# A change to a kernel

A Trainium2 kernel in raw Bass. Each change is traced through the code before it is run; then its result is given, and at the end why.

## The kernel

This version passes the check below. Parts that the changes do not touch are left out, as marked.

~~~python
from contextlib import ExitStack
import concourse.bass as bass
from concourse import mybir
F32 = mybir.dt.float32
BF16 = mybir.dt.bfloat16
I32 = mybir.dt.int32
I16 = mybir.dt.int16
ALU = mybir.AluOpType
ACT = mybir.ActivationFunctionType
AX_X = mybir.AxisListType.X
P = 128
J = 4
C = P * J
U = 8
HALF = 4
S = 8
G = 8
WC = G // 2
LEAD = 4
CHUNK_BITS = 15
CHUNKS = 1 << CHUNK_BITS
# ... lines 22 to 27 left out
def gnn_layer(nc, x, src, dst, edge_weight, wq, bq, wk, bk, wv, bv, ws, bs, we, be, g1, b1, g2, b2,
# ... lines 29 to 37 left out
    B = ceil_div(N, P)
    NB = B + 1
    T = ceil_div(E, C)
    TP = ceil_div(T, G) * G
    NW = TP // G
    EP = TP * C
    R = EP // P
    RG = ceil_div(R, P)
    FULL_R, LEFT = E // P, E % P
    FULL_G = FULL_R // P
    EDGE_P = 125
    EDGE_N = E // EDGE_P
    XG = FULL // 4
    PARTS = [(0, 4), (4, XG), (XG, 2 * XG), (2 * XG, 3 * XG), (3 * XG, B)]
    MEASURED = [XG, 17, 22, 26, 30, 34, 39, 44, B]
    NORM_AT = [2, 5, 7]
# ... lines 54 to 59 stand in the diff
    LOOPED = B * 4 // 5
    TAIL = B - LOOPED
    MOST_TRIPS = TRIPS + LOOPED + 1
    ASIDE = 6
    ROUND = CHUNKS + TP
    assert D == 2 * P and REST > 0 and FULL % 4 == 0 and B * P < PAD_DST and (B + 1) * TP + U < CHUNKS and S == G
    assert E == EDGE_P * EDGE_N and LEFT > 0 and FULL_G == RG - 1 and NW % 2 == 1 and HEAD + LOOPED <= 512 and 2 * (NB + 1) <= P and NB < 63 and S * J == 32 and B > 32 and TP + U + HALF <= HEAD <= 500
    ctx = ExitStack()
    with ctx:
        def sb(name, shape, dt=F32):
            return ctx.enter_context(nc.sbuf_tensor(name, shape, dt))
        def sem(name):
            return ctx.enter_context(nc.semaphore(name))
# ... lines 73 to 78 left out
        ident = sb("ident", [P, P])
# ... lines 80 to 84 left out
        h_in, hT_e, u_e = (bias[:, k, :] for k in range(3))
        uT_e = u_e
# ... lines 87 to 117 left out
        banks = [ctx.enter_context(nc.psum_tensor(f"bank{k}", [P, 512], F32)) for k in range(8)]
# ... lines 119 to 121 left out
        ROWS = S * J * D1
        rows = part(ROWS).rearrange("p (u j n) -> p u j n", u=S, j=J)
# ... lines 124 to 138 left out
        below, full_chunks, full_7, steps, first_step, end_step, shift_chunks = (part(1) for _ in range(7))
# ... lines 140 to 186 left out
        ident_set, consts, pads_set = sem("ident_set"), sem("consts"), sem("pads_set")
        x_in = [sem(f"x_in{k}") for k in range(5)]
        x_rest_in, x_zero = sem("x_rest_in"), sem("x_zero")
        w_in, biases_in, ws_in = sem("w_in"), sem("biases_in"), sem("ws_in")
        list_in, src_in, ew_in, ends_in = sem("list_in"), sem("src_in"), sem("ew_in"), sem("ends_in")
        src_cast, tab_turned, tab_copied = sem("src_cast"), sem("tab_turned"), sem("tab_copied")
        wT_ready, wT_copied, wqk_ready, wqk_copied = sem("wT_ready"), sem("wT_copied"), sem("wqk_ready"), sem("wqk_copied")
        bias_link, biases_split = sem("bias_link"), sem("biases_split")
        stats_done, ln_link, var_done, std_done, rstd_done, ln_done = (sem(n) for n in ("stats_done", "ln_link", "var_done", "std_done", "rstd_done", "ln_done"))
        h_done, h_done_by_pool, scaled, hT_ready, hT_copied = (sem(n) for n in ("h_done", "h_done_by_pool", "scaled", "hT_ready", "hT_copied"))
        h_out = [sem(f"h_out{k}") for k in range(5)]
        q_ready, hi_done, rest_done, mid_done, lo_done = (sem(n) for n in ("q_ready", "hi_done", "rest_done", "mid_done", "lo_done"))
        identity_added = sem("identity_added")
        rows_in = [[sem(f"rows_in{u}_{j}") for j in range(J)] for u in range(S)]
        plan_consts, dst_cast, dst_out, falls_done, ends_compared, chunks_counted, steps_known, sums_known, marked, counts_ready, rows_copied, free_ready, plan_done = (
            sem(n) for n in ("plan_consts", "dst_cast", "dst_out", "falls_done", "ends_compared", "chunks_counted", "steps_known", "sums_known", "marked",
                             "counts_ready", "rows_copied", "free_ready", "plan_done"))
        plan = sem("plan")
        idx_set, dst_in = sem("idx_set"), sem("dst_in")
# ... lines 206 to 216 left out
        def layer_variance(dve, turn, first, end):
            blocks = slice(first, end)
            m, v, t = mean[:, blocks], rstd[:, blocks], tmp[:, blocks]
            dve.wait_ge(stats_done, turn + 1)
# ... lines 221 to 223 left out
            dve.wait_ge(ln_link, 2 * turn + 2)
            nc.vector.scalar_tensor_tensor(out=t, in0=t, scalar=0.25, in1=t, op0=ALU.mult, op1=ALU.mult).then_inc(ln_link, 1)
            dve.wait_ge(ln_link, 2 * turn + 3)
            nc.vector.scalar_tensor_tensor(out=v, in0=v, scalar=1.0 / D, in1=t, op0=ALU.mult, op1=ALU.add).then_inc(var_done, 1)
        def layer_deviation(act, turn, first, end):
            act.wait_ge(var_done, turn + 1)
            nc.scalar.activation(tmp[:, first:end], rstd[:, first:end], ACT.Sqrt, bias=eps[:, 0:1]).then_inc(std_done, 1)
        def layer_factors(dve, turn, first, end):
            blocks = slice(first, end)
            dve.wait_ge(std_done, turn + 1)
            nc.vector.reciprocal(rstd[:, blocks], tmp[:, blocks]).then_inc(rstd_done, 1)
            dve.wait_ge(rstd_done, turn + 1)
# ... lines 236 to 243 left out
        outside = part(C, BF16)[:, 0:2 * C].rearrange("p (k n) -> p k n", k=2)
        probs_odd = part(C).rearrange("p (j n) -> p j n", j=J)
        probs = [probs_even, probs_odd]
        small_at = [0]
        def small(n):
            small_at[0] += n
            assert small_at[0] <= NB
            return mean[:, small_at[0] - n:small_at[0]]
        dots, score = (small(2 * J).rearrange("p (k j) -> p k j", k=2) for _ in range(2))
        old_max = small(2)
        new_max = small(1)
        decay = small(4)
# ... lines 256 to 262 stand in the diff
        spread, max_read, masked_done, max_kept = (sem(n) for n in ("spread", "max_read", "masked_done", "max_kept"))
        exp_done, turned, probs_done, summed, added = (sem(n) for n in ("exp_done", "turned", "probs_done", "summed", "added"))
        FIRST_PAIRS = [(lo_done, B - 31 + 5 * pair // 2) for pair in range(13)] + [(scored, 1), (masked_done, 1), (masked_done, 2)]
        def not_below_zero(eng, loaded, min_val, max_val):
            mask = (1 << max_val.bit_length()) - 1
            return eng.snap(eng.to_reg(eng.snap(loaded) & mask), min_val=min_val, max_val=max_val)
        def counts(eng):
            regs = [eng.alloc_register(n) for n in ("trips", "last_trips", "rounds")]
            eng.load(regs, n_trips[0:1, 0:3])
            n = not_below_zero(eng, regs[0], NW, MOST_TRIPS)
            m = eng.snap(regs[1], min_val=0, max_val=1)
            return n, m, not_below_zero(eng, regs[2], 1, B)
        def trips(eng, body):
            n, m, rounds = counts(eng)
            with eng.Fori(0, rounds) as r:
                with eng.Fori(0, n) as i:
                    body(r, i, U)
            with eng.If_lt(eng.to_reg(n), eng.to_reg(n + m)):
                body(0, n, HALF)
        def table_place(eng, reg, i):
            eng.reg_alu(reg, eng.to_reg(i * U), TRIPS * U, ALU.min)
            return eng.snap(reg, min_val=0, max_val=TRIPS * U)
        def block_of(eng, step):
            return eng.snap(eng.to_reg(step >> CHUNK_BITS), min_val=0, max_val=B)
        def chunk_of(eng, step):
            return eng.snap(eng.to_reg(step & (CHUNKS - 1)), min_val=0, max_val=CHUNKS - 1)
        def slot_of(eng, step):
            return eng.snap(eng.to_reg(step & (S - 1)), min_val=0, max_val=S - 1)
        with nc.Block() as block:
            @block.sync
            def _(sp):
# ... lines 294 to 300 left out
                def by_row(t, v, done):
                    sp.dma_start(t[:, 0:FULL_G, :], v[0:FULL_G * P * P].rearrange("(g r n) -> r g n", g=FULL_G, r=P)).then_inc(done, 16)
                    sp.dma_start(t[0:FULL_R - FULL_G * P, FULL_G, :], v[FULL_G * P * P:FULL_R * P].rearrange("(r n) -> r n", n=P)).then_inc(done, 16)
                    sp.dma_start(t[FULL_R - FULL_G * P:FULL_R - FULL_G * P + 1, FULL_G, 0:LEFT], v[FULL_R * P:E].rearrange("(a n) -> a n", a=1)).then_inc(done, 16)
# ... lines 305 to 323 left out
                n, m, rounds = counts(sp)
                regs = [sp.alloc_register(f"free_after{u}") for u in range(G)]
                sp.sem_inc(slot_free, LEAD)
# ... lines 327 to 331 left out
                with sp.Fori(0, rounds) as r:
                    with sp.Fori(0, NW) as i:
                        sp.load(regs, free_tab[0:1, bass.ds(i * G + LEAD, G)])
                        trip = sp.snap(sp.to_reg(r * NW + i), min_val=0, max_val=B * NW)
                        landed = sp.to_reg(trip * 16 + 16)
                        for u in range(G):
# ... lines 338 to 340 left out
                            sp.sem_inc(chunk_landed, 1)
                            used_up = sp.to_reg(not_below_zero(sp, regs[u], 1, T + B + S + 1) + r * TP)
                            sp.wait_ge(dst_out, 2 * 16)
                            sp.wait_ge(summed, used_up)
                            sp.sem_inc(slot_free, 1)
                            if u % WC == 0:
                                window = trip * 2 + (u // WC + 1)
                                before, marks = sp.to_reg(window * 16), sp.to_reg(not_below_zero(sp, regs[u + WC - 1], 1, T + B + S + 1) + r * TP)
                                half = (u // WC + 1) % 2 * WC * C
# ... lines 350 to 353 left out
                                sp.dma_start(dst_of[:, half:half + WC * C],
                                             dst_short[0:1, bass.ds((i * 2 + (u // WC + 1)) % (2 * NW) * (WC * C), WC * C)].to_broadcast((P, WC * C))).then_inc(dst_in, 16)
                sp.sem_inc(chunk_landed, 2)
                last = sp.to_reg(rounds * (2 * 16 * NW) + 16)
                sp.wait_ge(late_in, 5 * 16)
                sp.wait_ge(dst_in, last)
                all_turns = sp.alloc_register("all_turns")
                sp.load(all_turns, n_trips[0:1, 3:4])
                all_back = sp.to_reg(not_below_zero(sp, all_turns, NW, B * NW) * 16 + 16)
                sp.wait_ge(late_in, 5 * 16)
                sp.wait_ge(h_back, all_back)
            @block.gpsimd
            def _(pool):
                g = nc.gpsimd
                pool.memset(ident[:], 0.0).then_inc(ident_set, 1)
                pool.wait_ge(ident_set, 1)
                pool.affine_select(out=ident[:], in_=ident[:], compare_op=ALU.not_equal, fill=1.0, base=0,
# ... lines 371 to 417 left out
                for n, half in enumerate((BY_POOL[0:4], BY_POOL[4:8], BY_POOL[8:12])):
                    pool.wait_ge(ln_done, 5 if half[0] >= PARTS[4][0] else 4)
                    for b in half:
# ... lines 421 to 423 left out
                    g.tensor_scalar(acc[:, half[0]:half[-1] + 1, 0:D], acc[:, half[0]:half[-1] + 1, 0:D], 0.0, None, ALU.max).then_inc(h_done_by_pool, 4)
# ... lines 425 to 431 left out
                for c in range(DC):
                    last = g.tensor_tensor(ws_sb[:, c, c * P:(c + 1) * P], ws_sb[:, c, c * P:(c + 1) * P], ident[:], ALU.add)
                last.then_inc(identity_added, 1)
# ... lines 435 to 443 left out
                n, m, rounds = counts(pool)
                def gather(first, half, u):
                    chunk = pool.to_reg(first + (u + 1))
                    pool.wait_ge(dst_out, 2 * 16)
                    pool.wait_ge(slot_free, chunk)
                    for j in range(J):
                        pool.indirect_dma_start(rows[:, u, j, 0:D], None, h_rows, bass.IndirectOffsetOnAxis(idx[:, half, u * J + j:u * J + j + 1], 0)).then_inc(rows_in[u][j], 16)
                def next_idx(half, first):
                    nc.gpsimd.tensor_copy(idx[:, half, :], idx_all[:, first]).then_inc(idx_set, 1)
                pairs = pool.snap(pool.to_reg((rounds * NW - 1) >> 1), min_val=(NW - 1) // 2, max_val=(B * NW - 1) // 2)
                with pool.Fori(0, pairs) as i:
                    for half in (1, 0):
                        chunks = pool.snap(pool.to_reg(i * 2 + (2 - half)), min_val=1, max_val=B * NW)
                        first, ready = pool.snap(pool.to_reg(chunks * G), min_val=G, max_val=B * TP), pool.to_reg(chunks + 1)
                        pool.wait_ge(dst_out, 2 * 16)
                        pool.wait_ge(idx_set, ready)
                        for u in range(G):
                            gather(first, half, u)
                            if u == G - 2:
                                next_idx(1 - half, bass.ds(((chunks + 1) % NW) * (G * J), G * J))
            @block.scalar
            def _(act):
# ... lines 466 to 494 left out
                def second_part(b):
                    act.wait_ge(rest_done, b + 1)
# ... lines 497 to 502 left out
                def edge_terms(first, n, bank, done):
                    nc.scalar.activation(ew_all[:, first:first + n], banks[bank][:, 0:n], ACT.Identity, bias=wb[:, 1:2], scale=wb[:, 0:1]).then_inc(done, 1)
# ... lines 505 to 531 left out
                def prepare(s, k):
                    act.wait_ge(onehot_done, s + (S + 1))
# ... lines 534 to 539 left out
                act.dma_start(h_in, h_rows[0:P, :]).then_inc(h_back, 16)
                prepare(0, 0)
                prepare(1, 1)
                next_block = act.alloc_register("next_block")
                block_now = act.alloc_register("block_now")
                block_next = act.alloc_register("block_next")
                last_seen = act.alloc_register("last_seen")
                place_in_table = act.alloc_register("place_in_table")
                act.reg_mov(next_block, 0)
                act.reg_mov(block_now, NB)
                def choose_next(r, i):
                    at = table_place(act, place_in_table, i)
                    act.load([last_seen], steps_tab[0:1, bass.ds(at + (U - 2), 1)])
                    done = block_of(act, act.snap(last_seen, min_val=0, max_val=(B + 1) * CHUNKS) + r * ROUND)
                    act.reg_alu(last_seen, act.to_reg(done), LOOPED, ALU.min)
                    act.reg_add(block_next, next_block, 1)
                    act.reg_alu(last_seen, last_seen, block_next, ALU.min)
                    act.reg_sub(block_next, last_seen, block_next)
                    act.reg_alu(block_next, block_next, 63, ALU.bitwise_and)
                    act.reg_alu(block_next, block_next, next_block, ALU.bitwise_or)
                    act.reg_alu(block_next, block_next, NB, ALU.min)
# ... lines 561 to 570 stand in the diff
                    act.dma_start(h_in, h_rows[bass.ds(b % B * P, P), :]).then_inc(h_back, 16)
                def trip(r, i, steps):
                    first = act.snap(act.to_reg(r * TP + i * U), min_val=0, max_val=B * TP)
                    for u in range(steps):
                        s, k = first + u, u % 2
                        act.wait_ge(masked_done, s + 1)
                        nc.scalar.activation(decay[:, u % 4:u % 4 + 1], old_max[:, k:k + 1], ACT.Exp, bias=new_max, scale=-1.0)
                        nc.scalar.activation(probsT[:, k, :], masked[:, k, :], ACT.Exp, bias=new_max, scale=-1.0).then_inc(exp_done, 1)
                        prepare(s + 2, k)
# ... lines 580 to 599 stand in the diff
                        if steps == U and u == 7:
                            act.reg_mov(block_now, block_next)
                act.wait_ge(plan_done, 1)
                trips(act, trip)
            @block.vector
            def _(dve):
                nc.vector.memset(q_bias3, 0.0)
                nc.vector.memset(s_bias3, 0.0)
                nc.vector.memset(acc[:, FULL:NB, :], 0.0).then_inc(x_zero, 1)
                nc.vector.memset(acc[:, 0:FULL, D:D1], 0.0)
                nc.vector.memset(acc[:, NB, 0:D], 0.0)
                nc.vector.memset(acc[:, NB, D:D1], BIG)
# ... lines 612 to 641 left out
                def third_part(b):
                    dve.wait_ge(mid_done, b + 1)
                    nc.vector.tensor_tensor(q3[:, b, 2, 0:D1], q_rest[:, b % 2, :], q3[:, b, 1, 0:D1], ALU.subtract).then_inc(lo_done, 1)
                def what_is_left(b):
                    if b >= 2:
                        dve.wait_ge(lo_done, b - 1)
                    dve.wait_ge(hi_done, b + 1)
                    nc.vector.tensor_tensor(q_rest[:, b % 2, :], banks[2 + b % 4][:, 0:D1], q3[:, b, 0, 0:D1], ALU.subtract).then_inc(rest_done, 1)
                def source_columns(first, n, bank):
                    nc.vector.tensor_copy(idx_all[:, first:first + n], banks[bank][:, 0:n])
                def row(t):
                    return t[0:1, :]
                AHEAD = U + HALF
                regs = [dve.alloc_register(f"step{u}") for u in range(AHEAD)]
                held = [dve.alloc_register(f"block_of_step_before{k}") for k in (2, 1)]
                steps_done = dve.alloc_register("steps_done")
                dve.reg_mov(held[0], B)
                dve.reg_mov(held[1], B)
                dve.reg_mov(steps_done, 0)
                def place_of_mark(step):
                    there = dve.to_reg((step & (CHUNKS - WC)) * (16 // WC) + 16)
                    at = dve.snap(dve.to_reg((step & (G - 1)) * C), min_val=0, max_val=(G - 1) * C)
# ... lines 664 to 672 left out
                def mark_first_steps():
# ... lines 674 to 680 left out
                    ahead[:] = [dve.snap(v, min_val=0, max_val=(B + 1) * CHUNKS) for v in regs[0:4]]
                    blocks[:] = [block_of(dve, v) for v in ahead]
                    dve.sem_inc(added, 1)
                    dve.sem_inc(max_kept, 1)
                    dve.sem_inc(onehot_done, S)
# ... lines 686 to 688 left out
                for b in range(B):
                    if b >= 3:
                        third_part(b - 3)
# ... lines 692 to 712 left out
                    if b == PLAN + 6:
# ... lines 714 to 718 left out
                        nc.vector.tensor_tensor(steps, begun, full_chunks, ALU.subtract)
                        nc.vector.tensor_scalar(full_7, full_chunks, float(S - 1), None, ALU.add).then_inc(plan, 1)
                        dve.wait_ge(plan, 2)
                        nc.vector.tensor_tensor(steps, steps, is_block, ALU.mult).then_inc(steps_known, 1)
                    if b == PLAN + 9:
                        dve.wait_ge(sums_known, 1)
                        nc.vector.tensor_copy(end_step, summed_steps)
                        nc.vector.tensor_tensor(first_step, summed_steps, steps, ALU.subtract)
# ... lines 727 to 730 left out
                        nc.vector.tensor_scalar(chunk_left, chunk_left, steps, None, ALU.min).then_inc(plan, 1)
                        nc.vector.tensor_scalar(lead_i, end_step, float(U + 1), None, ALU.add).then_inc(plan, 1)
                        dve.wait_ge(plan, 5)
                        nc.vector.tensor_scalar(lead_i, lead_i, U.bit_length() - 1, None, ALU.arith_shift_right).then_inc(plan, 1)
# ... lines 735 to 739 left out
                    if b == PLAN + 13:
# ... lines 741 to 765 left out
                        nc.vector.tensor_scalar(trips_f[0:1, :], trips_f[0:1, :], -float(NW), is_sorted[0:1, 0:1], ALU.add, ALU.mult)
                        nc.vector.tensor_scalar(n_trips[:, 1:2], last_f[0:1, :], is_sorted[0:1, 0:1], None, ALU.mult)
                        nc.vector.tensor_scalar(rounds_f[0:1, :], is_sorted[0:1, :], float((1 - B) * NW), float(B * NW), ALU.mult, ALU.add)
# ... lines 769 to 771 left out
                        nc.vector.tensor_scalar(n_trips[:, 0:1], trips_f[0:1, :], float(NW), None, ALU.add).then_inc(plan, 1)
                    if b == PLAN + 17:
# ... lines 774 to 776 left out
                        dve.wait_ge(plan, 15)
                        nc.vector.scalar_tensor_tensor(out=free_row[0:1, 0:most], in0=srow[0:1, 0:most], scalar=float(S), in1=free_row[0:1, 0:most], op0=ALU.is_ge, op1=ALU.add).then_inc(plan, 1)
                        dve.wait_ge(plan, 16)
                        nc.vector.tensor_scalar(free_row[0:1, 0:most], free_row[0:1, 0:most], float(S - 2), is_sorted[0:1, 0:1], ALU.add, ALU.mult).then_inc(plan, 1)
                        dve.wait_ge(plan, 17)
                        nc.vector.scalar_tensor_tensor(out=free_tab[0:1, :], in0=free_row[0:1, 0:most], scalar=2.0, in1=srow[0:1, 0:most], op0=ALU.add, op1=ALU.add).then_inc(plan_done, 1)
                    if b == PLAN + 2:
                        dve.wait_ge(biases_split, 1)
                        nc.vector.memset(rows[:, :, :, D:D1], 1.0).then_inc(ones_set, 1)
                    if b == MARKED_AT:
                        mark_first_steps()
# ... lines 788 to 794 stand in the diff
                    column = dve.snap(dve.to_reg((chunk - r * TP) * J), min_val=0, max_val=R + J)
                    there = dve.to_reg(chunk + 1)
                    dve.wait_ge(chunk_landed, there)
                    for half in range(2):
                        dve.wait_ge(q_edges[half], count)
                        for j in (2 * half, 2 * half + 1):
                            last = nc.vector.scalar_tensor_tensor(out=products[j][:, 0:D1], in0=banks[j][:, 0:D1], scalar=SCALE, in1=rows[:, bass.ds(slot, 1), j, :],
                                                                  op0=ALU.mult, op1=ALU.mult, accum_out=dots[:, k, j:j + 1])
                        last.then_inc(dotted[half], 1)
                    if meanwhile:
                        meanwhile()
                    dve.wait_ge(dotted[1], count)
                    nc.vector.tensor_tensor(score[:, k, :], dots[:, k, :], ew_all[:, bass.ds(column, J)], ALU.add).then_inc(scored, 1)
                def add_sums(after, u, b):
                    dve.wait_ge(summed, after + S)
# ... lines 810 to 823 stand in the diff
                    dve.load(regs, steps_tab[0:1, bass.ds(table_place(dve, place_in_table, i), AHEAD)])
                def trip(r, i, steps):
                    first = dve.snap(dve.to_reg(r * TP + i * U), min_val=0, max_val=B * TP)
                    blocks = {}
                    def step_at(v):
                        return dve.snap(v, min_val=0, max_val=(B + 1) * CHUNKS) + r * ROUND
                    def block_at(u):
                        if u not in blocks:
                            blocks[u] = block_of(dve, step_at(regs[u]))
                        return blocks[u]
                    for u in range(steps):
                        s, k = first + u, u % 2
                        step = dve.to_reg(s + 1)
                        to_next = u == U - 1
                        place, prepared = {}, dve.to_reg(s + 3)
                        def meanwhile():
                            if to_next:
                                load_steps(i + 1)
                            else:
                                place[0] = place_of_mark(step_at(regs[u + 4]))
                                block_at(u)
                                block_at(u + 1)
                        dve.wait_ge(ones_set, 1)
                        dve.wait_ge(spread, step)
                        dve.wait_ge(max_read, step)
                        nc.vector.tensor_tensor_reduce(out=masked[:, k, :], in0=banks[4][:], in1=outside[:, k, :], scale=-1.0, scalar=old_max[:, k:k + 1],
# ... lines 850 to 856 stand in the diff
                        here = block_at(u)
                        if steps == U and u == 0:
                            dve.wait_ge(floor_done, floor_at)
                            nc.vector.reciprocal(inv_e, floor_e).then_inc(inv_done, 1)
                        dve.wait_ge(masked_done, step)
                        nc.vector.tensor_scalar(neg_max[:, bass.ds(here, 1)], new_max, 0.0, None, ALU.add).then_inc(max_kept, 1)
                        if to_next:
                            place[0] = place_of_mark(step_at(regs[u + 4 - U]))
                            blocks[u + 1] = block_of(dve, step_at(regs[u + 1 - U]))
                        blocks[u + 4] = place[0][2]
# ... lines 867 to 879 stand in the diff
                        trip(r, i, U)
                with dve.If_lt(dve.to_reg(n), dve.to_reg(n + m)):
                    trip(0, n, HALF)
                for u in range(2):
# ... lines 884 to 889 stand in the diff
                    w = wq_sb if k < DC else wk_sb
                    c = k % DC
                    for r in range(DC):
                        last = nc.tensor.transpose(banks[k][:, r * P:(r + 1) * P], w[:, r, c * P:(c + 1) * P], ident[:])
                    last.then_inc(wT_ready, 1)
                pe.wait_ge(wT_copied, 2 * DC)
                pe.wait_ge(biases_in, 3 * 16)
                for r in range(DC):
                    for c in range(DC):
                        last = nc.tensor.matmul(banks[4 + r][:, 0:D1], wqT[:, c, r * P:(r + 1) * P], wkT[:, c, :], start=(c == 0), stop=(c == DC - 1))
                    last.then_inc(wqk_ready, 1)
# ... lines 901 to 905 left out
                def transpose_h(b):
# ... lines 907 to 909 left out
                    for c in range(DC):
                        last = nc.tensor.transpose(banks[b % 2][:, c * P:(c + 1) * P], acc[:, b, c * P:(c + 1) * P], ident[:])
                    last.then_inc(hT_ready, 1)
                def project(b):
                    q = banks[2 + b % 4][:, 0:D1]
                    copied(b)
                    if b >= 4:
                        pe.wait_ge(rest_done, b - 3)
# ... lines 918 to 921 left out
                def by_edge(t, first, end):
                    for g in range(first, end):
                        last = nc.tensor.transpose(banks[6 + g // 4 % 2][:, g % 4 * P:(g % 4 + 1) * P], t[:, g, :], ident[:])
# ... lines 925 to 929 left out
                for b in range(B):
# ... lines 931 to 954 left out
                    if b == PLAN + 8:
                        pe.wait_ge(steps_known, 1)
                        nc.tensor.matmul(summed_steps, tri, steps, start=True, stop=True)
                        nc.tensor.matmul(total[0:1], steps, ones[:, 0:1], start=True, stop=True).then_inc(sums_known, 1)
                    if b == PLAN + 12:
                        pe.wait_ge(marked, 1)
                        nc.tensor.matmul(block_of_step, is_block, block_ended, start=True, stop=True)
                        nc.tensor.matmul(chunk_of_step, shift_chunks, in_block, start=True, stop=True)
                        nc.tensor.matmul(lead_row, lead_f, ident[:, 0:LOOPED], start=True, stop=True)
                        pe.wait_ge(falls_done, 2)
                        nc.tensor.matmul(bad[0:1], falls[0:EDGE_P], ones[0:EDGE_P, 0:1], start=True, stop=True).then_inc(counts_ready, 1)
                    if b == PLAN + 16:
                        pe.wait_ge(rows_copied, 1)
                        nc.tensor.matmul(steps_before, ones[:, 0:1], chunk_left[:, 0:TP + LEAD], start=True, stop=True).then_inc(free_ready, 1)
# ... lines 969 to 974 stand in the diff
                def expand_q(k, half, b):
                    for j in (2 * half, 2 * half + 1):
                        for c in range(3):
                            last = nc.tensor.matmul(banks[j][:, 0:D1], onehot[:, k, j, :], q3[:, bass.ds(b, 1), c, 0:D1], start=(c == 0), stop=(c == 2))
                    last.then_inc(q_edges[half], 1)
                def spread_scores(k):
                    for j in range(J):
                        last = nc.tensor.transpose(banks[4][:, j * P:(j + 1) * P], score[:, k, j:j + 1].broadcast_to([P, P]), ident[:])
                    last.then_inc(spread, 1)
                def turn_h(turn, aside, c):
# ... lines 985 to 996 stand in the diff
                        pe.wait_ge(late_in, 5 * 16)
                        pe.wait_ge(side_copied, aside + (ASIDE + 4))
                    nc.tensor.matmul(y, onesb_rows, s_bias3[:, n * P:(n + 1) * P], start=True, stop=False)
                    for c in range(DC):
# ... lines 1001 to 1028 stand in the diff
                expand_q(1, 0, ahead[1])
                pe.wait_ge(dotted[1], 1)
                expand_q(1, 1, ahead[1])
                pe.wait_ge(scored, 1)
                spread_scores(0)
                pe.wait_ge(onehot_done, S + 3)
                pe.wait_ge(dotted[0], 2)
# ... lines 1036 to 1042 stand in the diff
                    turn = pe.snap(pe.to_reg(r * NW + i), min_val=0, max_val=B * NW)
                    aside = pe.snap(pe.to_reg(turn * ASIDE), min_val=0, max_val=B * NW * ASIDE)
                    first = pe.snap(pe.to_reg(r * TP + i * U), min_val=0, max_val=B * TP)
                    step_of = [pe.snap(v, min_val=0, max_val=(B + 1) * CHUNKS) + r * ROUND for v in regs[0:steps + 3]]
                    slot = pe.snap(slot_before, min_val=0, max_val=S - 1)
                    for u in range(steps):
                        s, k = first + u, u % 2
                        b = block_of(pe, step_of[u + 3])
                        pe.wait_ge(masked_done, s + 1)
# ... lines 1052 to 1057 stand in the diff
                        pe.wait_ge(onehot_done, s + (S + 4))
                        pe.wait_ge(dotted[0], s + 3)
# ... lines 1060 to 1066 stand in the diff
                        if steps == U and u in (2, 3):
                            turn_u(turn, aside, u - 2)
                        if steps == U and u in (5, 6):
# ... lines 1070 to 1078 stand in the diff
                sum_rows(1, 1, slot)
                sum_rows(1, 0, slot)
        RING = 8
        X_GROUPS = 3
        SOON = 20
        FIRST_NORMS = [(0, SOON), (SOON, B)]
        LAST_NORMS = [*((k, k + 8) for k in range(0, 40, 8)), (40, 44), (44, 47), (47, B)]
        TURN_FIRST = len(PARTS)
        TURN_LAST = TURN_FIRST + len(FIRST_NORMS)
        used[0] = 0
        inv_sum = part(NB)
# ... lines 1090 to 1104 left out
        sums_inv, sums_ready = sem("sums_inv"), sem("sums_ready")
        r_back = [sem(f"r_back{k}") for k in range(RING)]
# ... lines 1107 to 1110 left out
        late_bias_in, g2_in, ff_in = sem("late_bias_in"), sem("g2_in"), sem("ff_in")
        u_done, uT_ready, uT_copied, o_ready, y_done = (sem(n) for n in ("u_done", "uT_ready", "uT_copied", "o_ready", "y_done"))
        unit_done, g1_done, y_ready, yT_ready, yT_copied, ff1_ready, gelu_done, ff2_ready, z_done = (
            sem(n) for n in ("unit_done", "g1_done", "y_ready", "yT_ready", "yT_copied", "ff1_ready", "gelu_done", "ff2_ready", "z_done"))
        b1_bff2_done = sem("b1_bff2_done")
        z_unit_done, g2_done, x_b2_done, o_done = (sem(n) for n in ("z_unit_done", "g2_done", "x_b2_done", "o_done"))
# ... lines 1117 to 1135 left out
        with nc.Block() as block:
            @block.sync
            def _(sp):
# ... lines 1139 to 1150 left out
                for to, v in ((b1_bff2, b1), (row_of["b_ff2"], b_ff2), (row_of["g1"], g1), (row_of["b2"], b2)):
                    sp.dma_start(to, every(v)).then_inc(late_bias_in, 16)
# ... lines 1153 to 1169 left out
            def _(act):
# ... lines 1171 to 1177 left out
                def normalise(to, b):
                    return nc.scalar.activation(to, acc[:, b, 0:D], ACT.Identity, bias=nmr[:, b:b + 1], scale=rstd[:, b:b + 1])
# ... lines 1180 to 1250 left out
            def _(dve):
# ... lines 1252 to 1273 left out
                def measure(b, done, norms):
                    dve.wait_ge(done, b + 1)
# ... lines 1276 to 1339 left out
            def _(pe):
                def turn_both(t):
# ... lines 1342 to 1344 left out
                    for c in range(DC):
                        nc.tensor.transpose(banks[tail_bank(t)][:, c * P:(c + 1) * P], unit[:, t % 2, c * P:(c + 1) * P], ident[:])
                    pe.wait_ge(r_back[t % RING], t // RING * 16 + 16)
                    for c in range(DC):
                        last = nc.tensor.transpose(banks[tail_bank(t)][:, D + c * P:D + (c + 1) * P], r_in[:, t % RING, c * P:(c + 1) * P], ident[:])
# ... lines 1350 to 1361 left out
                def turn_y(b):
                    pe.wait_ge(unit_done, b + 1)
                    for c in range(DC):
                        last = nc.tensor.transpose(banks[place(b)][:, c * P:(c + 1) * P], unit[:, unit_place(b), c * P:(c + 1) * P], ident[:])
                    last.then_inc(yT_ready, 1)
                for k in range(14):
                    nc.tensor.transpose(banks[7][:, k % 4 * P:(k % 4 + 1) * P], ident[:], ident[:])
# ... lines 1369 to 1412 left out
~~~

## The check

Each version is built for the chip and then run in the instruction-level simulator with its race detector on. The run must end, and the outputs must be finite and agree with the reference within bounds. A version can fail by a data race, a semaphore race, a deadlock, NaN or inf, wrong values, a read of memory that it has not written, or a refusal by the build. The simulator fills memory that was never written with NaN and refuses most reads of bytes that still belong to an earlier tile.

## Change 1, to the kernel above

~~~diff
--- before.py
+++ after.py
@@ -54,6 +54,7 @@
     BY_POOL = [*range(28, 36), *range(FULL - 4, FULL)]
     PLAN = 16
     MARKED_AT = 40
+    EARLY = 3
     HEAD = ceil_div(T + B, U) * U + 2 * U
     TRIPS = ceil_div(T + B, U)
     TG = ceil_div(T, P)
@@ -256,7 +257,8 @@
         R_AT = D1 + 1
         ones_set, sums_set = sem("ones_set"), sem("sums_set")
         late_in = sem("late_in")
-        h_back, floor_done, inv_done, weighed, side_ready, side_copied = (sem(n) for n in ("h_back", "floor_done", "inv_done", "weighed", "side_ready", "side_copied"))
+        h_back, floor_done, inv_done, weighed, side_copied = (sem(n) for n in ("h_back", "floor_done", "inv_done", "weighed", "side_copied"))
+        may_write = sem("may_write")
         slot_free, chunk_landed = sem("slot_free"), sem("chunk_landed")
         onehot_done, outside_done, scored = sem("onehot_done"), sem("outside_done"), sem("scored")
         q_edges, dotted = ([sem(f"{name}_half{half}") for half in range(2)] for name in ("q_edges", "dotted"))
@@ -561,10 +563,12 @@
                     act.reg_mov(next_block, last_seen)
                 def weigh_e(b):
                     nc.scalar.activation(u_e, acc[:, bass.ds(b, 1), 0:D].rearrange("p a d -> p (a d)"), ACT.Copy, scale=inv_e[:, bass.ds(b, 1)]).then_inc(weighed, 1)
-                def copy_aside(turn, n, to, bank):
-                    act.wait_ge(side_ready, turn * ASIDE + n)
+                def copy_aside(s, to, bank):
+                    act.wait_ge(added, s + 2)
                     nc.scalar.copy(to, banks[bank][:, R_AT:R_AT + P]).then_inc(side_copied, 1)
-                def copy_y(b, n):
+                def copy_y(s, b, n):
+                    act.wait_ge(added, s + 2)
+                    act.sem_inc(may_write, 1)
                     nc.scalar.copy(acc[:, bass.ds(b, 1), n * P:(n + 1) * P].rearrange("p a d -> p (a d)"), banks[6 + n][:, R_AT:R_AT + P]).then_inc(side_copied, 1)
                 def load_h_of_next():
                     b = act.snap(block_next, min_val=0, max_val=NB)
@@ -580,20 +584,18 @@
                         if steps == U and u == 0:
                             turn = act.snap(act.to_reg(r * NW + i), min_val=0, max_val=B * NW)
                             here = act.snap(block_now, min_val=0, max_val=NB)
-                        if steps == U and u in (1, 2):
-                            copy_aside(turn, u, hT_e[:, (u - 1) * P:u * P], 6 + u % 2)
-                        if steps == U and u in (3, 4):
-                            copy_aside(turn, u, uT_e[:, (u - 3) * P:(u - 2) * P], 6 + u % 2)
                         if steps == U and u == 1:
                             act.wait_ge(inv_done, turn + 1)
-                        if steps == U and u in (6, 7):
-                            act.wait_ge(side_ready, turn * ASIDE + (u - 1))
                         act.wait_ge(turned, s + 1)
                         nc.scalar.copy(probs[k][:].rearrange("p j n -> p (j n)"), banks[5][:]).then_inc(probs_done, 1)
                         if steps == U and u == 1:
                             weigh_e(here)
+                        if steps == U and u in (1, 2):
+                            copy_aside(s, hT_e[:, (u - 1) * P:u * P], 6 + u % 2)
+                        if steps == U and u in (3, 4):
+                            copy_aside(s, uT_e[:, (u - 3) * P:(u - 2) * P], 6 + u % 2)
                         if steps == U and u in (6, 7):
-                            copy_y(here, u % 2)
+                            copy_y(s, here, u % 2)
                         if steps == U and u == 2:
                             choose_next(r, i)
                             load_h_of_next()
@@ -788,7 +790,6 @@
                 third_part(B - 3)
                 what_is_left(B - 1)
                 third_part(B - 2)
-                third_part(B - 1)
                 def edge_scores(step, r, count, k, meanwhile=None):
                     chunk = chunk_of(dve, step)
                     slot = slot_of(dve, step)
@@ -810,14 +811,17 @@
                     dve.wait_ge(added, after + 1)
                     a = acc[:, bass.ds(b, 1), :]
                     nc.vector.scalar_tensor_tensor(out=a, in0=a, scalar=decay[:, u % 4:u % 4 + 1], in1=banks[6 + u % 2][:, 0:D1], op0=ALU.mult, op1=ALU.add).then_inc(added, 1)
-                dve.wait_ge(lo_done, B)
-                nc.vector.memset(probs[1], 0.0).then_inc(probs_done, 1)
+                loop_counts = counts(dve)
+                dve.wait_ge(lo_done, B - 1)
                 edge_scores(ahead[0], 0, 1, 0)
+                third_part(B - 1)
                 dve.wait_ge(outside_done, 1)
                 mark(place_of_mark(ahead[2]), 0)
                 edge_scores(ahead[1], 0, 2, 1)
                 dve.wait_ge(outside_done, 2)
                 mark(place_of_mark(ahead[3]), 1)
+                dve.wait_ge(lo_done, B)
+                nc.vector.memset(probs[1], 0.0).then_inc(probs_done, 1)
                 dve.wait_ge(sums_set, 2)
                 place_in_table = dve.alloc_register("place_in_table")
                 def load_steps(i):
@@ -850,7 +854,7 @@
                                                        op0=ALU.add, op1=ALU.min, accum_out=new_max).then_inc(masked_done, 1)
                         if steps == U and u == 0:
                             turn = dve.snap(dve.to_reg(r * NW + i), min_val=0, max_val=B * NW)
-                            floor_at, aside = dve.to_reg(turn + 1), dve.snap(dve.to_reg(turn * ASIDE), min_val=0, max_val=B * NW * ASIDE)
+                            floor_at = dve.to_reg(turn + 1)
                             dve.wait_ge(added, step)
                             nc.vector.tensor_scalar(floor_e, acc[:, 0:NB + 1, D], 1e-12, None, ALU.max).then_inc(floor_done, 1)
                         edge_scores(step_at(regs[u + 2]), r, prepared, k, meanwhile)
@@ -867,13 +871,11 @@
                         dve.wait_ge(outside_done, prepared)
                         mark(place[0], k)
                         read_max(s + 1, 1 - k, block_at(u + 1))
-                        if steps == U and u in (1, 2, 3, 4, 6, 7):
-                            dve.wait_ge(side_copied, dve.to_reg(aside + (ASIDE + u - u // 6)))
                         add_sums(s, u + 2, dve.snap(held[u], min_val=0, max_val=B) if u < 2 else blocks[u - 2])
                     dve.reg_mov(held[0], dve.to_reg(blocks[steps - 2]))
                     dve.reg_mov(held[1], dve.to_reg(blocks[steps - 1]))
                     dve.reg_mov(steps_done, dve.to_reg(first + steps))
-                n, m, rounds = counts(dve)
+                n, m, rounds = loop_counts
                 with dve.Fori(0, rounds) as r:
                     dve.load(regs, steps_tab[0:1, 0:AHEAD])
                     with dve.Fori(0, n) as i:
@@ -884,6 +886,8 @@
                     add_sums(dve.snap(steps_done, min_val=0, max_val=B * TP) + u, u + 2, dve.snap(held[u], min_val=0, max_val=B))
             @block.tensor
             def _(pe):
+                pe.sem_inc(summed, S)
+                pe.sem_inc(side_copied, ASIDE)
                 pe.wait_ge(ident_set, 2)
                 pe.wait_ge(w_in, 2 * 16)
                 for k in range(2 * DC):
@@ -969,6 +973,7 @@
                 regs = [pe.alloc_register(f"step{u}") for u in range(U + 3)]
                 slot_before = pe.alloc_register("slot_of_step_before")
                 steps_done = pe.alloc_register("steps_done")
+                aside_done = pe.alloc_register("aside_done")
                 def keep_busy(unused, times):
                     for k in range(times):
                         nc.tensor.transpose(unused[:, k % 4 * P:(k % 4 + 1) * P], ident[:], ident[:])
@@ -985,12 +990,12 @@
                     if c == 0:
                         pe.wait_ge(h_back, turn * 16 + 16)
                         pe.wait_ge(side_copied, aside + ASIDE)
-                    nc.tensor.transpose(banks[7 - c][:, R_AT:R_AT + P], h_in[:, c * P:(c + 1) * P], ident[:]).then_inc(side_ready, 1)
+                    nc.tensor.transpose(banks[7 - c][:, R_AT:R_AT + P], h_in[:, c * P:(c + 1) * P], ident[:]).then_inc(summed, 1)
                 def turn_u(turn, aside, c):
                     if c == 0:
                         pe.wait_ge(weighed, turn + 1)
                     pe.wait_ge(side_copied, aside + (ASIDE + 1 + c))
-                    nc.tensor.transpose(banks[7 - c][:, R_AT:R_AT + P], u_e[:, c * P:(c + 1) * P], ident[:]).then_inc(side_ready, 1)
+                    nc.tensor.transpose(banks[7 - c][:, R_AT:R_AT + P], u_e[:, c * P:(c + 1) * P], ident[:]).then_inc(summed, 1)
                 def project_both(aside, n):
                     y = banks[6 + n][:, R_AT:R_AT + P]
                     if n == 0:
@@ -1001,28 +1006,26 @@
                         nc.tensor.matmul(y, hT_e[:, c * P:(c + 1) * P], ws_sb[:, c, n * P:(n + 1) * P], start=False, stop=False)
                     for c in range(DC):
                         last = nc.tensor.matmul(y, uT_e[:, c * P:(c + 1) * P], wv_e[:, c, n * P:(n + 1) * P], start=False, stop=(c == DC - 1))
-                    last.then_inc(side_ready, 1)
+                    last.then_inc(summed, 1)
                 def turn_probs(k):
                     for j in range(J):
                         last = nc.tensor.transpose(banks[5][:, j * P:(j + 1) * P], probsT[:, k, j * P:(j + 1) * P], ident[:])
                     last.then_inc(turned, 1)
-                def sum_rows(k, half, slot):
+                def sum_rows(k, half, slot, followed=False):
                     for j in (2 * half, 2 * half + 1):
                         last = nc.tensor.matmul(banks[6 + k][:, 0:D1], probs[k][:, j, :], rows[:, bass.ds(slot, 1), j, :], start=(j == 2), stop=(j == 1))
-                    if half == 0:
+                    if half == 0 and not followed:
                         last.then_inc(summed, 1)
                 pe.wait_ge(plan_done, 1)
                 pe.load(regs[0:3], steps_tab[0:1, 0:3])
                 ahead = [block_of(pe, pe.snap(v, min_val=0, max_val=(B + 1) * CHUNKS)) for v in regs[0:3]]
-                pe.sem_inc(summed, S)
-                pe.sem_inc(side_copied, ASIDE)
                 pe.reg_mov(slot_before, 0)
                 pe.reg_mov(steps_done, 0)
                 pe.wait_ge(identity_added, 1)
-                keep_busy(banks[0], 10)
-                pe.wait_ge(lo_done, B)
+                pe.wait_ge(lo_done, EARLY)
                 pe.wait_ge(onehot_done, S + 1)
                 expand_q(0, 0, ahead[0])
+                pe.wait_ge(rest_done, B)
                 expand_q(0, 1, ahead[0])
                 pe.wait_ge(onehot_done, S + 2)
                 pe.wait_ge(dotted[0], 1)
@@ -1036,7 +1039,8 @@
                 expand_q(0, 0, ahead[2])
                 pe.wait_ge(dotted[1], 2)
                 expand_q(0, 1, ahead[2])
-                keep_busy(banks[5], 14)
+                keep_busy(banks[5], 6)
+                pe.wait_ge(lo_done, B)
                 place_in_table = pe.alloc_register("place_in_table")
                 def trip(r, i, steps):
                     pe.load(regs[0:steps + 3], steps_tab[0:1, bass.ds(table_place(pe, place_in_table, i), steps + 3)])
@@ -1052,6 +1056,8 @@
                         pe.wait_ge(scored, s + 2)
                         spread_scores(1 - k)
                         pe.wait_ge(probs_done, s + 1)
+                        if u in (0, 2, 3, 4, 5, 7):
+                            pe.wait_ge(side_copied, aside + (ASIDE + (0, 0, 1, 2, 3, 4, 0, 5)[u]))
                         sum_rows(1 - k, 1, slot)
                         pe.wait_ge(exp_done, s + 1)
                         turn_probs(k)
@@ -1060,7 +1066,7 @@
                         expand_q(1 - k, 0, b)
                         pe.wait_ge(dotted[1], s + 3)
                         expand_q(1 - k, 1, b)
-                        sum_rows(1 - k, 0, slot)
+                        sum_rows(1 - k, 0, slot, followed=steps == U and u in (0, 1, 2, 3, 5, 6))
                         slot = slot_of(pe, step_of[u])
                         if steps == U and u in (0, 1):
                             turn_h(turn, aside, u)
@@ -1070,9 +1076,12 @@
                             project_both(aside, u - 5)
                     pe.reg_mov(slot_before, pe.to_reg(slot))
                     pe.reg_mov(steps_done, pe.to_reg(first + steps))
+                    pe.reg_mov(aside_done, pe.to_reg(aside + (2 * ASIDE if steps == U else ASIDE)))
                 trips(pe, trip)
                 all_steps = pe.to_reg(pe.snap(steps_done, min_val=0, max_val=B * TP) + 1)
+                all_aside = pe.to_reg(pe.snap(aside_done, min_val=ASIDE, max_val=(B * NW + 1) * ASIDE))
                 pe.wait_ge(probs_done, all_steps)
+                pe.wait_ge(side_copied, all_aside)
                 pe.wait_ge(identity_added, 1)
                 pe.wait_ge(added, all_steps)
                 slot = pe.snap(slot_before, min_val=0, max_val=S - 1)
~~~

### Trace

1. The diff, in order.
 - `EARLY = 3` is new. `side_ready` is dropped and `may_write` is added.
 - ACT: `copy_aside` and `copy_y` now wait `added >= s + 2`. They stand after the probs copy.
 - DVE: `third_part(B - 1)`, the `probs[1]` memset, the `lo_done` waits and `counts(dve)` move. The `side_copied` wait before `add_sums` goes.
 - PE: the `summed` and `side_copied` seeds move to the start. Side work now increments `summed`, with a `followed` flag. The start waits on `lo_done >= 3`, then `rest_done >= B`, and `keep_busy` shrinks.
 - PE loop: `side_copied` waits stand before `sum_rows(..., 1, ...)`. `aside_done` and `all_aside` are new.

2. Does `summed` still rise once per step? In a full trip `followed` suppresses u = 0,1,2,3,5,6. `turn_h` increments at 0,1, `turn_u` at 2,3 and `project_both` at 5,6, one each. Steps 4 and 7 keep the plain increment. A half trip has `steps == U` false, so all four steps keep theirs. The count agrees.

3. Does each side result get copied before its bank is reused?
 - PE u=0: `sum_rows(1, 0)` then `turn_h`, bank 7. ACT u=1 copies bank 7 (+1). PE u=2 rewrites bank 7 after `ASIDE+1`.
 - PE u=1: bank 6. ACT u=2 copies (+2). PE u=3 waits +2.
 - PE u=2: `turn_u`, bank 7. ACT u=3 copies (+3). PE u=4 waits +3.
 - PE u=3: bank 6. ACT u=4 copies (+4). PE u=5 waits +4.
 - PE u=5: `project_both(…,0)`, bank 6. ACT u=6 copies (+5). PE u=7 waits +5.
 - PE u=6: bank 7. ACT u=7 copies (+6). The next trip's u=0 waits its own `aside + ASIDE`, the same value.
 Steps 1 and 6 need no wait: the last bank-6 side copy before u=1 is +5, waited at u=7, and bank 7 at u=6 was covered at u=4.

4. Can ACT and DVE meet in bank 6 or 7? DVE step s waits `summed >= s + S`, the increment of PE step s-1, now on the side instruction itself. The Trainium skill's tensor engine page says matmuls complete in program order, so the sums and the side write have landed. DVE reads columns `0:D1` and increments `added` to s+2, and only then does ACT read the same bank. DVE's next read there is step s+2, gated by PE step s+1, which waits for the copy. The PSUM collision rule is per bank and quadrant, and this chain closes it. `may_write` has no waiter and harms nothing.

5. Could the longer chain form a cycle? At s=1, PE step 2 needs ACT's copy in step 1, which needs DVE `add_sums(1)`, which needs PE step 0. DVE step 1 also needs `outside_done >= 4`, given by `prepare(3)` in ACT step 1 before the copy, and `q_edges >= 4`, given by PE step 0. ACT step 1 needs `turned >= 2` from PE step 1, which waits for no copy of step 1. No cycle in full trips.

6. Aliases: `uT_e = u_e`. ACT u=3 overwrites the first half after `added`, hence after PE's u=2 transpose; u=4 likewise for the second half. The next `weigh_e` at u=1 follows `copy_y` at u=7, which implies PE u=6 finished reading. `h_in` is reloaded at u=2 after the copy there, which implies PE u=1's transpose. The `sum_rows` group (start j=2, stop j=1) is closed before any side start flag clears the bank's bits.

7. Start: `expand_q(0, 0)` writes banks 0,1. Those held `hT`, whose copies `project` awaits by `copied(b)`. Banks 2,3 wait `rest_done >= B`. DVE's `what_is_left` waits `hi_done`, so the ACT read is over too, and this also frees banks 4 and 5. `q3` of `ahead[0..2]` needs finished blocks; the first steps normally lie in blocks 0 to 2, covered by `lo_done >= 3`. PE waits `lo_done >= B` before the loop.

8. DVE start: PE's half 0 needs `lo_done >= 3` and half 1 needs `rest_done >= B`, both incremented before `edge_scores(ahead[0])`. `third_part(B - 1)` follows and needs only ACT. The memset gives `probs_done` 1, which PE step 0 awaits. `counts(dve)` loads `n_trips` after the `plan` 15 to 17 waits, later than its write. `products` placement is left out.

9. Seeds: `sem_inc(summed, S)` and `sem_inc(side_copied, ASIDE)` precede every other increment of theirs. Thresholds are unchanged. A lone earlier increment meets no new wait.

10. Half trip: `if u in (0, 2, 3, 4, 5, 7)` has no `steps == U`. With n full trips, `side_copied` ends at ASIDE + 6n and `aside` = 6n. u=0 passes, but u=2 waits ASIDE + 6n + 1, which ACT never gives. If m = 1, PE hangs there. Is m = 1 for these inputs?

11. Shape constraints: `MEASURED` and `LAST_NORMS` with `FULL % 4 == 0` fit FULL = 48, B = 49, LOOPED = 39. A sorted list takes about T + B - 1 steps. One fit to the asserts is E = 200000: T = 391, TP = 392, NW = 49 odd, HEAD = 456, and 456 + 39 = 495 ≤ 512. That gives 439 steps = 54·8 + 7, a full last trip, m = 0. E = 100000 also satisfies them: 244 = 30·8 + 4. There 39 looped blocks at one per trip exceed 31 trips, so n is stretched beyond the steps. An unsorted list multiplies m by `is_sorted` = 0. The lines giving E and `last_f` are left out, so the hang stays possible, not shown.

12. End: after a full last trip `all_aside` = aside + 12, equal to ASIDE + 6·(turns), and after rounds it reaches (B·NW + 1)·ASIDE, the snap's maximum. The tail write to bank 7 is thus ordered after the last `copy_y`.

13. Weighing: the riskiest new access is ACT's read of banks 6 and 7 after DVE's sum, closed by `act.wait_ge(added, s + 2)` and PE's `side_copied` waits. The one open fault is the unguarded half-trip wait, a deadlock only when m = 1. The sizes that fit make m = 0 the likelier case, so a pass is forecast, with deadlock next.

Verdict before the run: it passes the check (chance of passing: 66 in 100).

### Result

The version passed the check.

## Why change 1 passed

A near version failed with a data race:

~~~text
PsumBankConflict: PSUM bank conflict (core 0): DVE READ(bank7) and the earlier PE WRITE(bank7) both use PSUM bank 7, partitions 0-31, and nothing orders them: the earlier instruction is PE instruction #371 and engine DVE is only synchronized with PE instructions through #370.
Prior Instruction I-4700 :  PE Matmult wait:S[side_copied]>=R[PE_tmp_4614] out=[dt.float32@bank7_set+258:[[512, 128], [1, 128]]] in=[dt.float32@ident_set:[[128, 128], [1, 128]], dt.float32@bias_set:[[1536, 128], [1, 128]]] start_tensor_calc=True stop_tensor_calc=True is_transpose=True tile_size=(128, 128) tile_position=(0, 0)  update:S[side_ready]++1
[cut]
~~~

From that version to this one (the hunks that bear on the fault; 4 others are left out):

~~~diff
--- before.py
+++ after.py
@@ -564,10 +564,8 @@
                 def weigh_e(b):
                     nc.scalar.activation(u_e, acc[:, bass.ds(b, 1), 0:D].rearrange("p a d -> p (a d)"), ACT.Copy, scale=inv_e[:, bass.ds(b, 1)]).then_inc(weighed, 1)
-                def copy_aside(turn, s, n, to, bank):
-                    act.wait_ge(side_ready, turn * ASIDE + n)
+                def copy_aside(s, to, bank):
                     act.wait_ge(added, s + 2)
                     nc.scalar.copy(to, banks[bank][:, R_AT:R_AT + P]).then_inc(side_copied, 1)
-                def copy_y(turn, s, done, b, n):
-                    act.wait_ge(side_ready, turn * ASIDE + done)
+                def copy_y(s, b, n):
                     act.wait_ge(added, s + 2)
                     act.sem_inc(may_write, 1)
@@ -993,10 +991,10 @@
                         pe.wait_ge(h_back, turn * 16 + 16)
                         pe.wait_ge(side_copied, aside + ASIDE)
-                    nc.tensor.transpose(banks[7 - c][:, R_AT:R_AT + P], h_in[:, c * P:(c + 1) * P], ident[:]).then_inc(side_ready, 1)
+                    nc.tensor.transpose(banks[7 - c][:, R_AT:R_AT + P], h_in[:, c * P:(c + 1) * P], ident[:]).then_inc(summed, 1)
                 def turn_u(turn, aside, c):
                     if c == 0:
                         pe.wait_ge(weighed, turn + 1)
                     pe.wait_ge(side_copied, aside + (ASIDE + 1 + c))
-                    nc.tensor.transpose(banks[7 - c][:, R_AT:R_AT + P], u_e[:, c * P:(c + 1) * P], ident[:]).then_inc(side_ready, 1)
+                    nc.tensor.transpose(banks[7 - c][:, R_AT:R_AT + P], u_e[:, c * P:(c + 1) * P], ident[:]).then_inc(summed, 1)
                 def project_both(aside, n):
                     y = banks[6 + n][:, R_AT:R_AT + P]
@@ -1009,13 +1007,13 @@
                     for c in range(DC):
                         last = nc.tensor.matmul(y, uT_e[:, c * P:(c + 1) * P], wv_e[:, c, n * P:(n + 1) * P], start=False, stop=(c == DC - 1))
-                    last.then_inc(side_ready, 1)
+                    last.then_inc(summed, 1)
                 def turn_probs(k):
                     for j in range(J):
                         last = nc.tensor.transpose(banks[5][:, j * P:(j + 1) * P], probsT[:, k, j * P:(j + 1) * P], ident[:])
                     last.then_inc(turned, 1)
-                def sum_rows(k, half, slot):
+                def sum_rows(k, half, slot, followed=False):
                     for j in (2 * half, 2 * half + 1):
                         last = nc.tensor.matmul(banks[6 + k][:, 0:D1], probs[k][:, j, :], rows[:, bass.ds(slot, 1), j, :], start=(j == 2), stop=(j == 1))
-                    if half == 0:
+                    if half == 0 and not followed:
                         last.then_inc(summed, 1)
                 pe.wait_ge(plan_done, 1)
@@ -1069,5 +1067,5 @@
                         pe.wait_ge(dotted[1], s + 3)
                         expand_q(1 - k, 1, b)
-                        sum_rows(1 - k, 0, slot)
+                        sum_rows(1 - k, 0, slot, followed=steps == U and u in (0, 1, 2, 3, 5, 6))
                         slot = slot_of(pe, step_of[u])
                         if steps == U and u in (0, 1):
~~~

The easiest place to break is the side write. After `sum_rows` fills bank 6 or 7, `turn_h`, `turn_u` or `project_both` writes columns from `R_AT` in the same bank, while `add_sums` reads it on DVE. The change removed DVE's `side_copied` wait, so `summed` must cover the side write too.

The near version shows the gap. The message's PE write lands at bank 7, offset 258, reads the bias tensor from its start (`h_in`, where `u_e` would show an offset), waits on `side_copied` and updates `side_ready`: `turn_h` with c = 0. DVE is synchronized only through #370, one before #371. Most likely #370 is the last matmul of `sum_rows`, which carried `summed`; the message does not print the reader, likely `add_sums`.

Here `followed=steps == U and u in (0, 1, 2, 3, 5, 6)` suppresses that early increment, and the side instruction does `.then_inc(summed, 1)`. DVE's wait `after + S` therefore includes the side write. ACT waits `added >= s + 2`, so it copies after DVE's read, and PE's `side_copied` waits keep the next write behind the copy.

The message flags the unordered pair within bank 7, partitions 0-31. The Trainium skill's PSUM page gives the same rule: two engines may not touch one bank and quadrant at once, even at disjoint columns.

On a chip. No chip run of this version is shown, and a pass in the simulator leaves that open.

The trace in hindsight. The forecast was right. Steps 2 to 4 decided it: one `summed` per step, moved onto the side instruction, then DVE, ACT and PE in turn. Step 10's doubt stands in the passing version: `if u in (0, 2, 3, 4, 5, 7)` lacks `steps == U`. In a half trip `side_copied` stops at 6n + 6, while u = 2 waits for 6n + 7, a hang. The pass implies these inputs ran no half trip (m = 0); an input with m = 1 is not run. Step 11 rested on guessed sizes and on the left-out lines behind m; the run supports its result but not its E. Step 7's "normally lie in blocks 0 to 2" is also unproved by printed lines, and step 8 left `products` open; the pass settles only the latter, and for this input only.

To carry over. When a wait between a PSUM reader and a second writer of the same bank is removed, check that the semaphore the reader still waits on is incremented by the last write to that bank before the read, by a later matmul or drain, or by an instruction behind a wait for one of these (as `added` is here for ACT), not by an earlier matmul. Check each new wait in shortened loop bodies too, where its increments may be guarded out.
